# A change to a kernel

A Trainium2 kernel in raw Bass. Each change is traced through the code before it is run; then its result is given, and at the end why.

## The inputs

From the reference program:

~~~python
kernel_name = 'mk_conv_attn_hybrid_d4_conv_nchw512_r4_bdd4ac'
~~~

The reference program's inputs, by name, type and shape:

~~~text
x: float32 [2, 128, 16, 16]
L0_conv_wq: float32 [16, 128]
L0_conv_bq: float32 [16]
L0_conv_wk: float32 [16, 128]
L0_conv_bk: float32 [16]
L0_conv_wv: float32 [128, 128]
L0_conv_bv: float32 [128]
L0_conv_gamma_pos: float32 [1]
L0_conv_gamma_chan: float32 [1]
L0_conv_alpha: float32 [1]
L0_conv_beta: float32 [1]
L1_conv_weight: float32 [128, 128, 3, 3]
L1_conv_bias: float32 [128]
L1_conv_mask_weight: float32 [128]
L1_conv_filter: float32 [128, 1]
L2_attn_W_Q: float32 [128, 128]
L2_attn_b_Q: float32 [128]
L2_attn_W_K: float32 [128, 128]
L2_attn_b_K: float32 [128]
L2_attn_W_V: float32 [128, 128]
L2_attn_b_V: float32 [128]
L2_attn_W_O: float32 [128, 128]
L2_attn_b_O: float32 [128]
L2_ffn_Wr: float32 [8, 128]
L2_ffn_br: float32 [8]
L2_ffn_W1: float32 [8, 128, 256]
L2_ffn_b1: float32 [8, 256]
L2_ffn_W2: float32 [8, 256, 128]
L2_ffn_b2: float32 [8, 128]
L3_attn_l_in_w: float32 [384, 128]
L3_attn_l_in_b: float32 [384]
L3_attn_l_out_w: float32 [128, 128]
L3_attn_l_out_b: float32 [128]
L3_attn_g_in_w: float32 [384, 128]
L3_attn_g_in_b: float32 [384]
L3_attn_g_out_w: float32 [128, 128]
L3_attn_g_out_b: float32 [128]
L3_attn_ffn_w1: float32 [512, 128]
L3_attn_ffn_b1: float32 [512]
L3_attn_ffn_w2: float32 [128, 512]
L3_attn_ffn_b2: float32 [128]
L3_attn_ln1_g: float32 [128]
L3_attn_ln1_b: float32 [128]
L3_attn_ln2_g: float32 [128]
L3_attn_ln2_b: float32 [128]
L3_ffn_gate_w: float32 [128, 16]
L3_ffn_routing_bias: float32 [16]
L3_ffn_w1: float32 [16, 128, 1365]
L3_ffn_w2: float32 [16, 128, 1365]
L3_ffn_w3: float32 [16, 1365, 128]
L3_ffn_sw1: float32 [128, 1365]
L3_ffn_sw2: float32 [128, 1365]
L3_ffn_sw3: float32 [1365, 128]
~~~

## The kernel

This version passes the check below. Parts that the changes do not touch are left out, as marked.

~~~python
from contextlib import ExitStack
import concourse.bass as bass
from concourse import mybir
F32 = mybir.dt.float32
BF16 = mybir.dt.bfloat16
F32R = mybir.dt.float32r
ALU = mybir.AluOpType
ACT = mybir.ActivationFunctionType
AX = mybir.AxisListType
C = 128
B = 2
SIDE = 16
# ... lines 13 to 25 left out
SLOTS = 128
HALF = SLOTS // 2
# ... lines 28 to 30 left out
MIN_PAIRS = 7
MAX_PAIRS = 20
NI = MAX_PAIRS + 2
STEPS3 = 2 * NI
ROW_ID, ROW_WEIGHT, ROW_EXPERT, ROW_W = C, C + 1, C + 1 + K3, C + 1 + 2 * K3
# ... lines 36 to 84 left out
    before = [ROWS4 * v + q + 1 for v in range(u) for q in range(ROWS4) if UNIT_BANKS[v][q] == UNIT_BANKS[u][r]]
# ... lines 86 to 88 left out
def build(nc, x_in, conv_w, taps_w, att_w, experts2_w, b2_w, l3_w, rows_w, sw1_in, sw2_in, sw3_in, w1_in, w2_in, w3_in, sorted_rows, out):
    with ExitStack() as ctx:
        sems = {}
        def sem(name):
            if name not in sems:
                sems[name] = ctx.enter_context(nc.semaphore(name))
            return sems[name]
        def sb(name, shape, dt=F32):
            return ctx.enter_context(nc.sbuf_tensor(name, shape, dt))
# ... lines 98 to 117 left out
        bank = [ctx.enter_context(nc.psum_tensor(f"bank{i}", [128, 512], F32)) for i in range(8)]
# ... lines 119 to 137 left out
        ident = sb("ident", [128, 128])
# ... lines 139 to 155 left out
        blank = sb("blank", [128, ROW_W])
# ... lines 157 to 197 left out
        token_rows = sb("token_rows", [128, NT, ROW_W])
# ... lines 199 to 206 left out
        nothing = sb("nothing", [1, 1])
# ... lines 208 to 245 left out
        p_edge = sb("p_edge", [128, B, EDGE_K])
        p_edgeT = sb("p_edgeT", [128, B, EDGE])
        nmax3 = late("early", [128, NT, HALVES, 128])
        p3 = room("keys", [128, 2, ROWS4, 512])
        o3 = late("early", [128, 2, 512])
        rd3 = sb("rd3", [128, 16])
        ob3 = late("early", [128, B, 2, 2, PIX])
        hf3 = room("keys", [128, FT, N])
        lg3 = sb("lg3", [128, NT, E3])
        m3 = sb("m3", [128, NT])
        NS = len(STREAMS)
        e3 = sb("e3", [128, NT, K3])
        s3 = sb("s3", [128, NT])
        lgm3 = sb("lgm3", [128, NT, K3])
        best = sb("best", [128, NT, 8])
        best_at = sb("best_at", [128, NT, 8], mybir.dt.uint32)
        best_no = token_rows[:, :, ROW_EXPERT:ROW_EXPERT + K3]
        same = room("mixture", [128, NT, K3, E3])
        chosen = sb("chosen", [128, NT, E3])
        chosen_bf = sb("chosen_bf", [128, NT, E3], BF16)
        place = sb("place", [128, NT, K3])
        place_of = sb("place_of", [128, NT, E3])
        pick = sb("pick", [128, 2, NT, SLOTS])
        place_blocks = sb("place_blocks", [128, NT, K3])
        run_base = sb("run_base", [128, NS, RUN])
        in_run = room("mixture", [128, NT * K3, NS * RUN])
        chosen_no = sb("chosen_no", [128, NT * K3])
        row_base = sb("row_base", [128, NT * K3])
        row_no = sb("row_no", [128, NT * K3], mybir.dt.int32)
        halves = sb("halves", [128, E3])
        keys3 = sb("keys3", [128, E3])
        keys_left = sb("keys_left", [128, E3])
        ranked = sb("ranked", [128, E3])
        placed = room("mixture", [128, E3, E3])
        run_key = sb("run_key", [128, NS * RUN])
        run_halves = sb("run_halves", [128, NS, RUN])
        run_expert = sb("run_expert", [128, NS, RUN])
        run_next = sb("run_next", [128, NS, RUN - 1])
        run_end = sb("run_end", [128, NS, RUN])
        reach = room("mixture", [128, NS, NI, RUN - 1])
        moved = room("mixture", [128, NS, NI, RUN - 1])
        past = room("mixture", [128, NS, NI])
        longest = sb("longest", [128, 2])
        plan = sb("plan", [128, 2, 2, NI, 2])
        plan_int = sb("plan_int", [1, 2, 2, NI, 2], mybir.dt.int32)
        pairs = sb("pairs", [128, 2])
        pairs_int = sb("pairs_int", [1, 2], mybir.dt.int32)
        w1 = [[sb(f"w1_0{x}", [128, H_PAD]) for x in range(2)], [late("late", [128, H_PAD]) for x in range(2)]]
        w2 = [[sb(f"w2_0{x}", [128, H_PAD]) for x in range(2)], [late("late", [128, H_PAD]) for x in range(2)]]
        w3 = [[sb(f"w3_0{x}", [128, HT, C]) for x in range(2)], [late("late", [128, HT, C]) for x in range(2)]]
        silu = room("mixture", [128, 2, 512])
        hs = room("mixture", [128, 3, N])
        he = room("mixture", [128, 2, HT, SLOTS])
# ... lines 299 to 304 stand in the diff
        slot_weight = sb("slot_weight", [128, 2])
        slot_weights = sb("slot_weights", [128, K3])
        slot_expert = sb("slot_expert", [128, NI * 2])
        block = ctx.enter_context(nc.Block())
        @block.sync
        def _(sp):
            sp.dma_start(x0[:], x_in.rearrange("b c n -> c b n")).then_inc(sem("x_in"), 16)
            sp.dma_start(rows[:], rows_w.partition_broadcast(128)).then_inc(sem("rows_in"), 16)
            sp.dma_start(taps[:], taps_w).then_inc(sem("taps_in"), 16)
            sp.dma_start(att[:], att_w).then_inc(sem("att_in"), 16)
            sp.dma_start(b2[:], b2_w).then_inc(sem("b2_in"), 16)
            sp.dma_start(l3[:], l3_w).then_inc(sem("l3_in"), 16)
            for p in range(STEPS2):
                sp.dma_start(ew2[p][:], experts2_w[p, :, :]).then_inc(sem(f"ew2_in{p}"), 16)
            sp.wait_ge(sem("masks_made"), 1)
            sp.dma_start(sorted_rows.rearrange("k p w -> p k w"), blank[:].unsqueeze(1).broadcast_to([128, STEPS3, ROW_W]))\
                .then_inc(sem("rows_blank"), 16)
            for e in range(STEPS2, E2):
                p = e % STEPS2
                sp.wait_ge(sem("expert2_mm"), CREDIT + e - STEPS2 + 1)
                sp.dma_start(ew2[p][:], experts2_w[e, :, :]).then_inc(sem(f"ew2_in{p}"), 16)
            def load_up(p, x, a1, a2):
                sp.dma_start(w1[p][x][:, 0:H3], a1).then_inc(sem(f"up_in{p}{x}"), 16)
                sp.dma_start(w2[p][x][:, 0:H3], a2).then_inc(sem(f"up_in{p}{x}"), 16)
            def load_down(p, x, a3):
                sp.dma_start(w3[p][x][:, :, :].rearrange("p t d -> p (t d)"), a3).then_inc(sem(f"down_in{p}{x}"), 16)
            load_up(0, 0, sw1_in, sw2_in)
            load_down(0, 0, sw3_in)
            def up_weights(e):
                return (w1_in[bass.ds(e, 1), :, :].rearrange("e c h -> c (e h)"),
                        w2_in[bass.ds(e, 1), :, :].rearrange("e c h -> c (e h)"))
            def down_weights(e):
                return w3_in[bass.ds(e, 1), :, :].rearrange("e p h -> p (e h)")
            def expert(k, x):
                return sp.value_load(plan_int[0:1, 0, x, :, :].rearrange("a i l -> a (i l)")[:, bass.ds(k, 1)],
                                     min_val=0, max_val=E3 - 1)
            def is_other(k, x):
                return sp.value_load(plan_int[0:1, 1, x, :, :].rearrange("a i l -> a (i l)")[:, bass.ds(k, 1)],
                                     min_val=0, max_val=1)
            sp.wait_ge(sem("plan_ready"), 1)
            first = [expert(0, x) for x in range(2)]
            for x in range(2):
                load_up(1, x, *up_weights(first[x]))
            for x in range(2):
                load_down(1, x, down_weights(first[x]))
            second = [expert(1, x) for x in range(2)]
            load_up(0, 1, *up_weights(second[1]))
            load_down(0, 1, down_weights(second[1]))
            sp.wait_ge(sem("sb_mm"), HT)
# ... lines 354 to 364 stand in the diff
                sp.wait_ge(sem("b3_mm"), 3 * k)
                load_rows(p, k)
                for x in range(2):
                    with sp.If(other[x] > 0):
                        load_up(p, x, *up_weights(e[x]))
                    with sp.If(other[x] < 1):
                        sp.sem_inc(sem(f"up_in{p}{x}"), 32)
                sp.wait_ge(sem("down_mm"), k + 1)
                sp.sem_inc(sem("down_seen"), 1)
                for x in range(2):
                    with sp.If(other[x] > 0):
                        load_down(p, x, down_weights(e[x]))
                    with sp.If(other[x] < 1):
                        sp.sem_inc(sem(f"down_in{p}{x}"), 16)
            sp.wait_ge(sem("pairs_ready"), 1)
            n_pairs = sp.value_load(pairs_int[0:1, 0:1], min_val=MIN_PAIRS, max_val=MAX_PAIRS)
            with sp.Fori(1, n_pairs) as i:
                load_step(1, 2 * i)
                load_step(0, 2 * i + 1)
            single = sp.value_load(pairs_int[0:1, 1:2], min_val=0, max_val=1)
            with sp.If(single > 0):
                load_step(1, 2 * n_pairs)
            with sp.If(single < 1):
                load_rows(1, 2 * n_pairs)
            sp.wait_ge(sem("out_ready"), 1)
            sp.dma_start(out.rearrange("b c n -> c b n"), outT[:]).then_inc(sem("out_stored"), 16)
            sp.wait_ge(sem("out_stored"), 16)
        @block.gpsimd
        def _(pool):
            def select(out, pattern, base, mult, op, fill):
                return nc.gpsimd.affine_select(out=out, in_=out, compare_op=op, fill=fill, base=base, pattern=pattern,
                                               channel_multiplier=mult)
            made = [0]
            def make(ins):
                made[0] += 1
                ins.then_inc(sem("pool_step"), 1)
                pool.wait_ge(sem("pool_step"), made[0])
            nc.gpsimd.memset(ones_bf[:], 1.0).then_inc(sem("ones_bf_made"), 1)
            make(nc.gpsimd.memset(ident[:], 0.0))
            make(select(ident[:], [[-1, 128]], 0, 1, ALU.not_equal, 1.0))
            make(nc.gpsimd.memset(eps[:], EPS))
            nc.gpsimd.memset(ones[:], 1.0).then_inc(sem("ident_made"), 1)
            nc.gpsimd.memset(pad[:], 0.0).then_inc(sem("pad_made"), 1)
            g = group_mean[:].rearrange("p (g c) -> p g c", c=GROUP)
            make(nc.gpsimd.memset(group_mean[:], 1.0 / GROUP))
            make(select(g, [[-GROUP, C // GROUP], [0, GROUP]], 0, 1, ALU.is_ge, 0.0))
            make(select(g, [[GROUP, C // GROUP], [0, GROUP]], GROUP - 1, -1, ALU.is_ge, 0.0))
            nc.gpsimd.iota(ramp[:], pattern=[[1, SIDE]], base=1, channel_multiplier=0,
                           allow_small_or_imprecise_dtypes=True).then_inc(sem("group_made"), 1)
            g = head_block[:].rearrange("p (g c) -> p g c", c=HD)
            make(nc.gpsimd.memset(head_block[:], 1.0))
            make(select(g, [[-HD, HEADS], [0, HD]], 0, 1, ALU.is_ge, 0.0))
            make(select(g, [[HD, HEADS], [0, HD]], HD - 1, -1, ALU.is_ge, 0.0))
# ... lines 418 to 434 left out
            make(nc.gpsimd.tensor_copy(ident_bf[:], ident[:]))
# ... lines 436 to 444 left out
            make(nc.gpsimd.iota(stream_at[:], pattern=[[HALF, 2], [SLOTS, 2], [0, RUN]], base=0, channel_multiplier=0,
# ... lines 446 to 451 left out
            pool.sem_inc(sem("masks_made"), 1)
# ... lines 453 to 461 left out
            pool.sem_inc(sem("values_made"), 1)
# ... lines 463 to 466 left out
            pool.sem_inc(sem("values_made"), 1)
            pool.wait_ge(sem("rows_blank"), 16)
            pool.wait_ge(sem("row_no_ready"), 1)
            every_row = sorted_rows.rearrange("k p w -> (k p) w")
            for t in range(NT):
                for c in range(K3):
                    at = t * K3 + c
                    nc.gpsimd.indirect_dma_start(every_row, bass.IndirectOffsetOnAxis(ap=row_no[:, at:at + 1], axis=0),
                                                 token_rows[:, t, :], None).then_inc(sem("rows_sorted"), 16)
        @block.tensor
        def _(pe):
            mm = nc.tensor.matmul
            tr = nc.tensor.transpose
# ... lines 480 to 483 left out
            pe.sem_inc(sem("expert2_mm"), CREDIT)
            pe.sem_inc(sem("down_mm"), 1)
            pe.sem_inc(sem("scatter_mm"), 1)
            pe.sem_inc(sem("b3_mm"), len(GROUPS))
# ... lines 488 to 495 left out
            for t in range(NT):
                last = tr(bank[3][:, 128 * t:128 * t + 128], xf[:, 128 * t:128 * t + 128], ident[:])
# ... lines 498 to 515 left out
            for b in range(B):
                keep_warm(7, WARM_ATTEND0[b])
                pe.wait_ge(sem("p0_ready"), 4 * b + 4)
                for j in range(2):
                    for t in range(2):
                        last = tr(bank[b][:, j * PIX + 128 * t:j * PIX + 128 * t + 128],
                                  p0[:, b, t, 128 * j:128 * j + 128], ident[:])
                last.then_inc(sem("p0T_mm"), 1)
            pe.wait_ge(sem("pc_ready"), B)
            for b in range(B):
                last = tr(bank[2][:, C * b:C * b + C], pc[:, b, :], ident[:])
# ... lines 527 to 545 left out
            def turn_x2(b):
                pe.wait_ge(sem("x2_ready"), b + 1)
                for t in range(2):
                    last = tr(bank[7 if b else 3][:, 128 * t:128 * t + 128], x2[:, b, 128 * t:128 * t + 128], ident[:])
# ... lines 550 to 560 left out
            def ln_transpose(k, b, spare):
                keep_warm(spare, WARM_NORM[k])
                for t in range(NT):
                    pe.wait_ge(sem("y_ready"), NT * turn_of(k) + t + 1)
                    tr(bank[b + t // 2][:, 128 * (t % 2):128 * (t % 2) + 128], y[k][:, t, :], ident[:]).then_inc(sem("yT_mm"), 1)
# ... lines 566 to 584 left out
            for t in range(NT):
                pe.wait_ge(sem("kqb_ready"), t // 2 + 1)
                last = mm(bank[1][:, 128 * t:128 * t + 128], kqb[:, t // 2, :], ident[:], start=False,
# ... lines 588 to 590 left out
            for b in range(B):
                pe.wait_ge(sem("ek_ready"), b + 1)
                for t in range(2):
                    last = tr(bank[3][:, (2 * b + t) * 128:(2 * b + t) * 128 + 128], ek[:, b, 128 * t:128 * t + 128],
                              ident[:])
# ... lines 596 to 605 left out
            for t in range(NT):
                last = tr(bank[3][:, 128 * t:128 * t + 128], eq[:, t, :], ident[:])
# ... lines 608 to 619 left out
            for t in range(NT):
                last = mm(bank[7][:, 128 * t:128 * t + 128],
                          rden2[:, t, :, :].rearrange("p h c -> p (h c)"), ident[:],
# ... lines 623 to 665 left out
            for t in range(NT):
                last = tr(bank[0][0:E2, 128 * t:128 * t + 128], comb2[:, t, :], ident[:])
# ... lines 668 to 706 left out
            def score(to, s, half, r, one, other, n, first):
                rows4 = slice(32 * r, 32 * r + 32)
                return mm(to, one[s][half][rows4, first[0]:first[0] + 128], other[s][half][rows4, first[1]:first[1] + n],
# ... lines 710 to 736 left out
            def turn_maxima(s, half):
# ... lines 738 to 741 left out
                for t in range(NT):
                    last = tr(bank[5 if s else half][:, 128 * t:128 * t + 128], nmax3[:, t, half, :], ident[:])
# ... lines 744 to 779 left out
            def turn_edges():
                pe.wait_ge(sem("edge3_ready"), B)
                for b in range(B):
                    last = tr(bank[7][0:EDGE_K, 128 + EDGE * b:128 + EDGE * b + EDGE], p_edge[0:EDGE, b, :],
                              ident[0:EDGE, 0:EDGE])
# ... lines 785 to 800 left out
            def attend_local(u, a):
# ... lines 802 to 810 left out
                for w, (start, first, end) in enumerate(WINDOWS):
                    for i in range(ROWS4):
# ... lines 813 to 815 left out
                        else:
                            part = 128 * (w + a) - start
                            keys, p = slice(0, 128), p3[:, u % 2, i, part + first:part + end]
                        last = mm(to[r:r + 32, a * PIX + first:a * PIX + end], vl[keys, b * len(WINDOWS) + w, h, :], p,
# ... lines 820 to 878 left out
                images_product(bank[1 + f], c3("ffn1")[:, 128 * f:128 * f + 128], LN_MID3).then_inc(sem("ff3_mm"), 1)
            for b in range(B):
                for f in range(FT):
                    pe.wait_ge(sem("hf3_ready"), f + 1)
                    for t in range(2):
                        token = b * PIX + 128 * t
                        last = mm(bank[0 if b else 6][:, 128 * t:128 * t + 128], hf3[:, f, token:token + 128],
                                  c3("ffn2")[:, C * f:C * f + C], start=(f == 0 and t == 0),
                                  stop=(f == FT - 1 and t == 1), skip_group_check=True)
                last.then_inc(sem("ffn3_mm"), 1)
            keep_warm(1, WARM_NORM[LN_END3])
            pe.wait_ge(sem("lmv_ready"), LN_FFN3 + 1)
            for q in range(NT):
                mm(bank[7][:, 128 * q:128 * q + 128], t5[:, q, :], ident[:], start=(q == 0), stop=False,
                   skip_group_check=True)
            ln_transpose(LN_FFN3, 5, spare=1)
            yt = yT[LN_FFN3]
            for t in range(NT):
                wait_turned(LN_FFN3, t // 2)
                last = mm(bank[4][:, E3 * t:E3 * t + E3], yt[:, 128 * t:128 * t + 128], c3("gate"), start=True, stop=True)
            last.then_inc(sem("route_mm"), 1)
            def shared_up(t):
                if t >= 2:
                    pe.wait_ge(sem("hs_ready"), t - 1)
                if t == 0:
                    pe.wait_ge(sem("up_in00"), 32)
                mm(bank[t % 2][:, :], w1[0][0][:, 128 * t:128 * t + 128], yt[:], start=True, stop=True)\
                    .then_inc(sem("sa_mm"), 1)
                mm(bank[2 + t % 2][:, :], w2[0][0][:, 128 * t:128 * t + 128], yt[:], start=True, stop=True)\
                    .then_inc(sem("sb_mm"), 1)
            def shared_down(t):
                m = 128 if t < HT - 1 else H_LAST
                if t == 0:
                    pe.wait_ge(sem("down_in00"), 16)
                pe.wait_ge(sem("hs_ready"), t + 1)
                return mm(bank[7][:, :], w3[0][0][0:m, t, :], hs[0:m, t % 3, :], start=False, stop=False,
                          skip_group_check=True)
            def places():
                pe.wait_ge(sem("chosen_ready"), 1)
                flat = chosen_bf[:].rearrange("p t e -> p (t e)")
                mm(bank[6][:, 0:NT * E3], earlier_bf[:], flat, start=True, stop=False, skip_group_check=True)
                for t in range(NT - 1):
                    mm(bank[6][:, E3 * (t + 1):E3 * NT].rearrange("p (t e) -> p t e", e=E3), ones_bf[:],
                       chosen_bf[:, t, :].unsqueeze(1).broadcast_to([128, NT - 1 - t, E3]),
                       start=False, stop=False, skip_group_check=True)
                for t in range(NT):
                    last = mm(bank[6][:, E3 * NT:E3 * NT + E3], ones_bf[:], chosen_bf[:, t, :],
                              start=False, stop=(t == NT - 1), skip_group_check=True)
                last.then_inc(sem("places_mm"), 1)
            def gather_first(k):
                pe.wait_ge(sem("pick_ready"), 2 * k + 2)
                for t in range(NT):
# ... lines 931 to 939 stand in the diff
            for t in range(HT):
                shared_up(t)
                if t == 1:
                    places()
                if t == HT - 1:
                    for k in range(2):
                        gather_first(k)
                if t >= 1:
                    shared_down(t - 1).then_inc(sem("shared_down"), 1)
# ... lines 949 to 956 stand in the diff
                    count = uses + (p == 0 and x == 0)
                    pe.wait_ge(sem(f"up_in{p}{x}"), 32 * count)
                pe.wait_ge(sem("xe_ready"), k + 1)
                for g, (t0, t1) in enumerate(GROUPS):
                    slot = (3 * (1 - p) + g) % 2
                    pe.wait_ge(sem("he_ready"), 3 * k + g + 1)
                    for w, b, name in ((w1, slot, "a3_mm"), (w2, 2 + slot, "b3_mm")):
                        for t in range(t0, t1):
                            for x in range(2):
                                to = SLOTS * (t - t0) + HALF * x
                                for r in (0, HALF):
                                    last = mm(bank[b][r:r + HALF, to:to + HALF],
                                              w[p][x][:, 128 * t + r:128 * t + r + HALF],
# ... lines 970 to 977 stand in the diff
                for x in range(2):
                    pe.wait_ge(sem(f"down_in{p}{x}"), 16 * (uses + (p == 0 and x == 0)))
                for t in range(HT):
                    for g, (t0, _) in enumerate(GROUPS):
                        if t == t0:
                            pe.wait_ge(sem("he_ready"), CREDIT + 3 * k + g + 1)
                    m = 128 if t < HT - 1 else H_LAST
                    for x in range(2):
                        r = HALF * x
                        last = mm(bank[5][r:r + HALF, 0:C], he[0:m, p, t, r:r + HALF], w3[p][x][0:m, t, :],
                                  start=(t == 0), stop=(t == HT - 1), tile_position=(0, r))
                last.then_inc(sem("down_mm"), 1)
            n_pairs = pe.value_load(pairs_int[0:1, 0:1], min_val=MIN_PAIRS, max_val=MAX_PAIRS)
            with pe.Fori(0, n_pairs) as i:
                compute(1, 2 * i, i + 1)
                compute(0, 2 * i + 1, i + 1)
            single = pe.value_load(pairs_int[0:1, 1:2], min_val=0, max_val=1)
            with pe.If(single > 0):
                compute(1, 2 * n_pairs, n_pairs + 1, last_step=True)
                pe.wait_ge(sem("ye_ready"), 2 * n_pairs + 2)
                scatter(1).then_inc(sem("out_mm"), 1)
            with pe.If(single < 1):
                pe.wait_ge(sem("ye_ready"), 2 * n_pairs + 1)
                scatter(0).then_inc(sem("out_mm"), 1)
        @block.scalar
        def _(act):
            nc.scalar.dma_start(conv[:], conv_w).then_inc(sem("conv_in"), 16)
            act.wait_ge(sem("ident_made"), 1)
            nc.scalar.activation(nothing[:], ones[0:1, 0:1], ACT.Exp).then_inc(sem("table_loaded"), 1)
            act.wait_ge(sem("table_loaded"), 1)
            act.sem_inc(sem("h2_ready"), 2 * CREDIT)
            def copy(dst, src):
                return nc.scalar.activation(dst, src, ACT.Copy)
            act.wait_ge(sem("conv_in"), 16)
            act.wait_ge(sem("project0_mm"), 1)
            nc.scalar.activation(q0[:], bank[0][0:C8, :], ACT.Identity, bias=cc("bq")[0:C8, :]).then_inc(sem("qk0_ready"), 1)
            act.wait_ge(sem("project0_mm"), 3)
            copy(x0T[:].rearrange("p t c -> p (t c)"), bank[3][:, :]).then_inc(sem("x0T_ready"), 1)
            for b in range(B):
                act.wait_ge(sem("nmax0_ready"), b + 1)
                for t in range(2):
                    nc.scalar.activation(p0[:, b, t, :], bank[4 + b][:, PIX * t:PIX * t + PIX], ACT.Exp,
                                         bias=nmax0[:, b, t:t + 1], accum_out=sum0[:, b, t:t + 1])\
                        .then_inc(sem("exp0"), 1)
            act.wait_ge(sem("minc_ready"), 1)
            for b in range(B):
                nc.scalar.activation(pc[:, b, :], bank[6][:, C * b:C * b + C], ACT.Exp, bias=minc[:, b:b + 1], scale=-1.0,
                                     accum_out=sumc[:, b:b + 1]).then_inc(sem("expc"), 1)
            for b in range(B):
                act.wait_ge(sem("p0T_mm"), b + 1)
                copy(p0T[:, b, :, :].rearrange("p t n -> p (t n)"), bank[b][:, :]).then_inc(sem("p0T_ready"), 1)
            nc.scalar.activation(nothing[:], ones[0:1, 0:1], ACT.Abs_reciprocal_sqrt).then_inc(sem("table_loaded"), 1)
# ... lines 1030 to 1126 left out
            def activate(p, k):
                for g, (t0, t1) in enumerate(GROUPS):
                    slot = (3 * (1 - p) + g) % 2
                    n = SLOTS * (t1 - t0)
# ... lines 1131 to 1139 left out
            n_pairs = act.value_load(pairs_int[0:1, 0:1], min_val=MIN_PAIRS, max_val=MAX_PAIRS)
            with act.Fori(0, n_pairs) as i:
# ... lines 1142 to 1144 left out
            with act.If(single > 0):
                activate(1, 2 * n_pairs)
        @block.vector
        def _(dve):
# ... lines 1149 to 1152 left out
            def note(ins):
                done[0] += 1
                ins.then_inc(sem("dve_step"), 1)
            def settle(ins=None):
                if ins is not None:
                    note(ins)
                dve.wait_ge(sem("dve_step"), done[0])
            def flat(x):
                return x.rearrange("p a b -> p (a b)")
            dve.sem_inc(sem("y2_added"), CREDIT)
            dve.sem_inc(sem("he_ready"), CREDIT)
            dve.sem_inc(sem("ye_ready"), 1)
            dve.sem_inc(sem("spread_ready"), 1)
            dve.wait_ge(sem("conv_in"), 16)
            note(tt(mix[:, 0:1], cc("alpha"), cc("gamma_pos"), ALU.mult))
            note(tt(mix[:, 1:2], cc("beta"), cc("gamma_chan"), ALU.mult))
            note(stt(mix[:, 2:3], cc("alpha"), 1.0, cc("beta"), ALU.add, ALU.add))
            settle(stt(mask_w[:], cc("filter"), 1.0, cc("mask_weight"), ALU.is_equal, ALU.mult))
            note(ts(mask_w[:], mask_w[:], -2.0 / (SIDE - 1), None, ALU.mult))
            dve.wait_ge(sem("project0_mm"), 2)
            ts(k0[:], bank[1][0:C8, :], cc("bk")[0:C8, :], None, ALU.add).then_inc(sem("qk0_ready"), 1)
            dve.wait_ge(sem("rows_in"), 16)
# ... lines 1175 to 1197 left out
            for b in range(B):
# ... lines 1199 to 1201 left out
                note(nc.vector.bn_aggr(gmv[:, b, :], gst[:, b, :]))
            settle()
            dve.sem_inc(sem("moments_ready"), 1)
            dve.wait_ge(sem("group_made"), 1)
            for b in range(B):
                grid = x1[:, b, :].rearrange("p (h w) -> p h w", h=SIDE)
                note(nc.vector.tensor_reduce(sums[:, 0, b, :], grid, AX.X, ALU.add))
                note(nc.vector.tensor_reduce(sums[:, 1, b, :], grid.rearrange("p h w -> p w h"), AX.X, ALU.add))
            dve.wait_ge(sem("group_mm"), 1)
            note(tt(gdev[:], gmv[:, :, 0], bank[0][:, 0:B], ALU.subtract))
# ... lines 1212 to 1214 left out
            note(nc.vector.tensor_reduce(total[:], sums[:, 0, :, :], AX.X, ALU.add))
# ... lines 1216 to 1220 left out
            note(stt(total[:], gm[:], -float(PIX), total[:], ALU.mult, ALU.add))
            note(stt(moment[:], gm[:].unsqueeze(1).broadcast_to([128, 2, B]), -float(SIDE * sum(range(SIDE + 1))),
# ... lines 1223 to 1230 left out
            for b in range(B):
                note(ts(gn[:, b, :, :].rearrange("p h w -> p (h w)"), x1[:, b, :], gm[:, b:b + 1], gr[:, 2, b:b + 1],
                        ALU.subtract, ALU.mult))
            r = gr[:, 2, :]
            note(tt(moment[:], moment[:], r.unsqueeze(1).broadcast_to([128, 2, B]), ALU.mult))
# ... lines 1236 to 1245 left out
            note(ts(dist[:, 0, :, :], dist[:, 0, :, :], mask_w[:], 1.0, ALU.mult, ALU.add))
# ... lines 1247 to 1259 left out
            def measure(k, src, tiles, gain=None):
                for t in tiles:
                    note(nc.vector.bn_stats(lst[:, t, :], src(t)))
# ... lines 1263 to 1265 left out
                if tiles[-1] == NT - 1:
                    last.then_inc(sem("lmv_ready"), 1)
                    dve.wait_ge(sem("lmv_ready"), k + 1)
                    note(ts(lve[:, k, :], lmv[:, k, :, 1], EPS, None, ALU.add))
                else:
                    settle(last)
                if gain is not None:
                    for t in tiles:
                        note(stt(z3[:, t, :], src(t), lmv[:, k, t, 0:1], gain, ALU.subtract, ALU.mult))
            def normalise(k, src, gain=None, shift=None, out=None, measured=0):
# ... lines 1276 to 1279 left out
                for t in range(NT):
# ... lines 1281 to 1287 left out
                    else:
                        note(ins)
# ... lines 1290 to 1328 left out
            note(tt(t2[:], t2[:], row("bO", NT), ALU.add))
# ... lines 1330 to 1347 left out
            def compare(x, cmp, n):
                other = x[:].unsqueeze(2).broadcast_to([128, NT, n, n])
                own = x[:].unsqueeze(3).broadcast_to([128, NT, n, n])
                note(tt(tiles(cmp[:, 0, :, :], n), other, own, ALU.is_gt))
# ... lines 1352 to 1370 left out
            for part in (spread, ye_hi, ye_lo):
                note(ts(part[:, 0, :], slot_no[:, 0:part.shape[2]], 0.0, None, ALU.mult))
            with dve.Fori(0, E2 // STEPS2) as i:
                for p in range(STEPS2):
# ... lines 1375 to 1377 left out
                    for t in range(NT):
                        last = stt(t4[:, t, :], bank[2 + p % 2][:, 128 * t:128 * t + 128],
                                   comb2[:, t, bass.ds(e, 1)], t4[:, t, :], ALU.mult, ALU.add)
                    last.then_inc(sem("t4_added"), 1)
                    dve.wait_ge(sem("t4_added"), e + 2)
                    dve.sem_inc(sem("y2_added"), 1)
# ... lines 1384 to 1464 left out
            note(tt(u3[:], u3[:], row("l_out_b", NT), ALU.add))
# ... lines 1466 to 1475 left out
            note(tt(t4[:], t4[:], row("ln2_b", NT), ALU.add))
# ... lines 1477 to 1486 left out
            for t in range(NT):
                note(nc.vector.max(best[:, t, :], lg3[:, t, :]))
# ... lines 1489 to 1491 left out
            def choose_experts():
                for t in range(NT):
                    note(nc.vector.max_index(best_at[:, t, :], best[:, t, :], lg3[:, t, :]))
                settle()
                settle(nc.vector.tensor_copy(best_no, best_at[:, :, 0:K3]))
                note(nc.vector.tensor_copy(chosen_no[:].rearrange("p (t c) -> p t c", c=K3), best_at[:, :, 0:K3]))
# ... lines 1498 to 1507 left out
            def weigh():
# ... lines 1509 to 1511 left out
                note(tt(token_rows[:, :, ROW_WEIGHT:ROW_WEIGHT + K3], e3[:],
                        s3[:].unsqueeze(2).broadcast_to([128, NT, K3]), ALU.mult))
            def find_places():
# ... lines 1515 to 1522 left out
                note(stt(place[:], place_blocks[:], float(2 * SLOTS - HALF), place[:], ALU.mult, ALU.add))
            def choose_first(k, x):
                e = dve.value_load(plan_int[0:1, 0, x, 0, k:k + 1], min_val=0, max_val=E3 - 1)
                tt(pick[:, k, :, HALF * x:HALF * x + HALF], slot_no[:, 0:HALF].unsqueeze(1).broadcast_to([128, NT, HALF]),
                   place_of[:, :, bass.ds(e, 1)].broadcast_to([128, NT, HALF]), ALU.is_equal).then_inc(sem("pick_ready"), 1)
            def copy_first(k):
                dve.wait_ge(sem("first_rows_mm"), k + 1)
                nc.vector.tensor_copy(slot_rows[:, 1 - k, :], bank[5 + k][:, 0:ROW_W]).then_inc(sem("first_rows_in"), 1)
            def find_rows():
                settle(tt(run_base[:], run_end[:], run_halves[:], ALU.subtract))
                settle(stt(run_base[:], run_base[:], float(2 * SLOTS), stream_at[:], ALU.mult, ALU.add))
                settle(tt(in_run[:], chosen_no[:].unsqueeze(2).broadcast_to([128, NT * K3, NS * RUN]),
                          flat(run_expert[:]).unsqueeze(1).broadcast_to([128, NT * K3, NS * RUN]), ALU.is_equal))
                settle(tt(in_run[:], in_run[:], flat(run_base[:]).unsqueeze(1).broadcast_to([128, NT * K3, NS * RUN]),
                          ALU.mult))
                settle(nc.vector.tensor_reduce(row_base[:], in_run[:], AX.X, ALU.add))
                tt(row_no[:], row_base[:], flat(place[:]), ALU.add).then_inc(sem("row_no_ready"), 1)
            def rank_experts():
                dve.wait_ge(sem("places_mm"), 1)
                settle(ts(halves[:], bank[6][:, E3 * NT:E3 * NT + E3], 1.0 / HALF, (HALF - 1) / (2.0 * HALF), ALU.mult, ALU.add))
                settle(ts(halves[:], halves[:], ROUND, ROUND, ALU.add, ALU.subtract))
                settle(stt(keys3[:], halves[:], float(E3), minus_expert[:], ALU.mult, ALU.add))
                settle(nc.vector.max(ranked[:, 0:8], keys3[:]))
                settle(nc.vector.match_replace(keys_left[:], ranked[:, 0:8], keys3[:], -float(2 * E3)))
                settle(nc.vector.max(ranked[:, 8:E3], keys_left[:]))
                settle(tt(placed[:], order[:], ranked[:].unsqueeze(1).broadcast_to([128, E3, E3]), ALU.mult))
                settle(nc.vector.tensor_reduce(run_key[:], placed[:], AX.X, ALU.add))
            def lay_runs():
                n, k = flat(run_halves[:]), flat(run_expert[:])
                settle(ts(n, run_key[:], 1.0 / E3, (E3 - 1) / (2.0 * E3), ALU.mult, ALU.add))
                settle(ts(n, n, ROUND, ROUND, ALU.add, ALU.subtract))
                note(stt(k, n, float(E3), run_key[:], ALU.mult, ALU.subtract))
                note(nc.vector.tensor_copy(run_end[:, :, 0], run_halves[:, :, 0]))
                settle(tt(run_end[:, :, 1], run_halves[:, :, 0], run_halves[:, :, 1], ALU.add))
                note(tt(run_next[:], run_expert[:, :, 1:RUN], run_expert[:, :, 0:RUN - 1], ALU.subtract))
                settle(tt(run_end[:, :, 2], run_end[:, :, 1], run_halves[:, :, 2], ALU.add))
                note(tt(run_end[:, :, 3], run_end[:, :, 2], run_halves[:, :, 3], ALU.add))
                settle(tt(reach[:], slot_no[:, 0:NI].unsqueeze(1).unsqueeze(3).broadcast_to([128, NS, NI, RUN - 1]),
                          run_end[:, :, 0:RUN - 1].unsqueeze(2).broadcast_to([128, NS, NI, RUN - 1]), ALU.is_ge))
            def by_stream(q):
                return plan[:, q, :, :, :].rearrange("p x i l -> p x l i")
            def streams(v):
                return v.rearrange("p (x l) i -> p x l i", x=2)
            def plan_experts():
                settle(tt(moved[:], reach[:], run_next[:].unsqueeze(2).broadcast_to([128, NS, NI, RUN - 1]), ALU.mult))
                settle(nc.vector.tensor_reduce(past[:], moved[:], AX.X, ALU.add))
                settle(tt(by_stream(0), streams(past[:]), streams(run_expert[:, :, 0:1]).broadcast_to([128, 2, 2, NI]),
                          ALU.add))
                settle(tt(plan[:, 1, :, 1:NI, :], plan[:, 0, :, 1:NI, :], plan[:, 0, :, 0:NI - 1, :], ALU.not_equal))
                settle(nc.vector.tensor_copy(plan_int[:].rearrange("p q x i l -> p (q x i l)"),
                                             plan[0:1, :, :, :, :].rearrange("p q x i l -> p (q x i l)")))
                dve.sem_inc(sem("plan_ready"), 1)
            def count_pairs():
                for x in range(2):
                    part = slice(HALF * x, HALF * x + HALF)
                    note(nc.vector.tensor_copy(slot_expert[part, :], plan[part, 0, x, :, :].rearrange("p i l -> p (i l)")))
                settle(tt(longest[:], run_end[:, 0:2, RUN - 1], run_end[:, 2:4, RUN - 1], ALU.max))
                note(stt(pairs[:, 0:1], longest[:, 0:1], -1.0, longest[:, 1:2], ALU.add, ALU.max))
# ... lines 1581 to 1591 stand in the diff
            def spread_slots(p, k):
# ... lines 1593 to 1599 stand in the diff
                    n = SLOTS * (t1 - t0)
                    dve.wait_ge(sem("b3_mm"), len(GROUPS) + 3 * k + g + 1)
                    dve.wait_ge(sem("silu_ready"), 3 * k + g + 1)
                    tt(he[:, p, t0:t1, :].rearrange("p t s -> p (t s)"), bank[2 + slot][:, 0:n], silu[:, slot, 0:n],
                       ALU.mult).then_inc(sem("he_ready"), 1)
# ... lines 1605 to 1611 stand in the diff
            note(nc.vector.memset(plan[:, 1, :, 0:1, :], 0.0))
            choose_experts()
            weigh()
            shared(0)
            rank_experts()
            shared(1)
            lay_runs()
            shared(2)
            plan_experts()
            shared(3)
            find_places()
            shared(4)
            find_rows()
            shared(5)
            count_pairs()
            for k in range(2):
                for x in range(2):
                    choose_first(k, x)
                    shared(6 + 2 * k + x)
            for k in range(2):
# ... lines 1632 to 1644 stand in the diff
    import numpy as np
    a = {k: np.asarray(v) for k, v in inputs.items()}
    def pack(at, n, parts):
        out = np.zeros((128, n), np.float32)
        for name, (first, count) in at.items():
            v = parts[name]
            out[0:v.shape[0], first:first + count] = v
        return out
    def col(v, n=1):
        return v.reshape(n, -1).T
    def scalar(v):
        return np.broadcast_to(v.reshape(1, 1), (128, 1))
    conv = pack(CONV_AT, CONV_N, {
        "wq": a["L0_conv_wq"].T, "wk": a["L0_conv_wk"].T, "wv": a["L0_conv_wv"].T,
        "bq": col(a["L0_conv_bq"]), "bk": col(a["L0_conv_bk"]),
        "gamma_pos": scalar(a["L0_conv_gamma_pos"]), "gamma_chan": scalar(a["L0_conv_gamma_chan"]),
        "alpha": scalar(a["L0_conv_alpha"]), "beta": scalar(a["L0_conv_beta"]),
        "conv_bias": col(a["L1_conv_bias"]), "mask_weight": col(a["L1_conv_mask_weight"]),
        "filter": a["L1_conv_filter"].reshape(C, 1)})
    att = pack(ATT_AT, ATT_N, {
        "WQ": a["L2_attn_W_Q"].T, "WK": a["L2_attn_W_K"].T, "WV": a["L2_attn_W_V"].T, "WO": a["L2_attn_W_O"].T,
        "bQ": col(a["L2_attn_b_Q"]), "bK": col(a["L2_attn_b_K"]), "Wr": a["L2_ffn_Wr"].T})
    experts2 = np.concatenate([
        a["L2_ffn_W1"], a["L2_ffn_W2"].reshape(E2, 2, 128, C).transpose(0, 2, 1, 3).reshape(E2, 128, 2 * C),
        a["L2_ffn_b1"].reshape(E2, 2, 128).transpose(0, 2, 1)], axis=2)
    def spread_heads(v):
        out = np.zeros((2, 4, 32, v.shape[1]), np.float32)
        out[:, :, 0:HD, :] = v.reshape(2, 4, HD, v.shape[1])
        return out.reshape(2, 128, v.shape[1]).transpose(1, 0, 2).reshape(128, 2 * v.shape[1])
    def by_halves(v):
        return spread_heads(v).reshape(128, 2, v.shape[1]).transpose(2, 1, 0).reshape(v.shape[1], 2 * 128)
    parts = {"ffn1": a["L3_attn_ffn_w1"].T,
             "ffn2": a["L3_attn_ffn_w2"].T.reshape(FT, 128, C).transpose(1, 0, 2).reshape(128, FT * C),
             "ffn_b1": col(a["L3_attn_ffn_b1"], FT), "gate": a["L3_ffn_gate_w"]}
    for s in "gl":
        w, b = a[f"L3_attn_{s}_in_w"], a[f"L3_attn_{s}_in_b"]
        parts |= {f"{s}_in": np.concatenate([by_halves(w[0:C]), by_halves(w[C:2 * C]), w[2 * C:].T], axis=1),
                  f"{s}_out": spread_heads(a[f"L3_attn_{s}_out_w"].T), f"{s}_bq": spread_heads(b[0:C].reshape(C, 1)),
                  f"{s}_bk": spread_heads(b[C:2 * C].reshape(C, 1))}
    l3 = pack(L3_AT, L3_N, parts)
    def by_partition(w):
        tall = np.zeros((w.shape[0], HT * 128, C), np.float32)
        tall[:, 0:H3, :] = w
        return tall.reshape(w.shape[0], HT, 128, C).transpose(0, 2, 1, 3).reshape(w.shape[0], 128, HT * C)
    rows = {"bv": "L0_conv_bv", "bV": "L2_attn_b_V", "bO": "L2_attn_b_O", "br": "L2_ffn_br", "g_out_b": "L3_attn_g_out_b",
            "l_out_b": "L3_attn_l_out_b", "ffn_b2": "L3_attn_ffn_b2", "ln1_g": "L3_attn_ln1_g",
            "ln1_b": "L3_attn_ln1_b", "ln2_g": "L3_attn_ln2_g", "ln2_b": "L3_attn_ln2_b",
            "routing_bias": "L3_ffn_routing_bias"}
    return {
        "x": a["x"].reshape(B, C, PIX),
        "conv": conv,
        "taps": a["L1_conv_weight"].transpose(1, 2, 3, 0).reshape(C, 9, C),
# ... lines 1697 to 1705 left out
def kernel(**inputs):
# ... lines 1707 to 1713 left out
    sorted_rows = nc.dram_tensor("sorted_rows", (STEPS3, SLOTS, ROW_W), F32, kind="Internal").ap()
    build(nc, *args, sorted_rows, out)
    got = run_bass_kernel_spmd(nc, [arrays], core_ids=[0])
    return got.results[0]["out"].reshape(B, C, SIDE, SIDE)
~~~

## The check

Each version is built for the chip and then run in the instruction-level simulator with its race detector on. The run must end, and the outputs must be finite and agree with the reference within bounds. A version can fail by a data race, a semaphore race, a deadlock, NaN or inf, wrong values, a read of memory that it has not written, or a refusal by the build. The simulator fills memory that was never written with NaN and refuses most reads of bytes that still belong to an earlier tile. The race detector takes semaphore waits and drains, with what follows from them, as order. Queue order serves between TensorE's matmuls and transposes, except in the row-tile case below; on another engine it does not order a compute instruction's write after an earlier compute instruction's read, whatever the distance. It also counts as data races, when nothing orders them, two engines on one PSUM bank and 32-partition quadrant, reads included; two matmuls from different row tiles of one tiling mode into one bank and quadrant; and two Pool instructions in which different Q7 cores both read or both write the same 16 partitions, the cores being counted from each operand's start partition. A wait on an engine's compute instruction covers its earlier compute instructions. Most reads of SBUF or PSUM bytes last written under another tensor's name are refused, padding included.

## Change 1, to the kernel above

~~~diff
--- before.py
+++ after.py
@@ -299,6 +299,7 @@
         xe = room("mixture", [128, 2, SLOTS])
         outT = room("mixture", [128, B, PIX])
         slot_rows = sb("slot_rows", [128, 2, ROW_W])
+        slot_blocks = sb("slot_blocks", [128, 2, C])
         spread = sb("spread", [128, 2, N], F32R)
         ye_hi = sb("ye_hi", [128, 2, C], F32R)
         ye_lo = sb("ye_lo", [128, 2, C], F32R)
@@ -354,11 +355,17 @@
             load_up(0, 0, *up_weights(second[0]))
             sp.wait_ge(sem("down_mm"), 2)
             load_down(0, 0, down_weights(second[0]))
+            def load_blocks(p, rows_of):
+                for j in range(C // 32):
+                    sp.dma_start(slot_blocks[32 * j:32 * j + 32, p, :].rearrange("s (i c) -> s i c", c=32),
+                                 rows_of[:, 32 * j:32 * j + 32].rearrange("(i s) c -> s i c", s=32))\
+                        .then_inc(sem(f"rows_in{p}"), 16)
             def load_rows(p, k):
                 sp.wait_ge(sem("spread_ready"), k)
                 sp.wait_ge(sem("rows_sorted"), 16 * NT * K3)
-                sp.dma_start(slot_rows[:, p, :], sorted_rows[bass.ds(k, 1), :, :].rearrange("k p w -> (k p) w"))\
-                    .then_inc(sem(f"rows_in{p}"), 16)
+                rows_of = sorted_rows[bass.ds(k, 1), :, :].rearrange("k p w -> (k p) w")
+                load_blocks(p, rows_of)
+                sp.dma_start(slot_rows[:, p, C:ROW_W], rows_of[:, C:ROW_W]).then_inc(sem(f"rows_in{p}"), 16)
             def load_step(p, k):
                 e = [expert(k, x) for x in range(2)]
                 other = [is_other(k, x) for x in range(2)]
@@ -931,9 +938,8 @@
                     last = mm(bank[5 + k][:, 0:ROW_W], pick[:, k, t, :], token_rows[:, t, :], start=(t == 0),
                               stop=(t == NT - 1))
                 last.then_inc(sem("first_rows_mm"), 1)
-            def turn_rows(p, k, uses):
-                pe.wait_ge(sem(f"rows_in{p}"), 16 * uses)
-                tr(bank[4][:, 0:SLOTS], slot_rows[:, p, 0:C], ident[:]).then_inc(sem("xe_mm"), 1)
+            def turn_rows(p):
+                tr(bank[4 if p else 6][:, 0:SLOTS], slot_rows[:, p, 0:C], ident[:]).then_inc(sem("xe_mm"), 1)
             def scatter(p):
                 mm(bank[7][:, :], ye_hi[:, p, :], spread[:, p, :], start=False, stop=False, skip_group_check=True)
                 return mm(bank[7][:, :], ye_lo[:, p, :], spread[:, p, :], start=False, stop=False, skip_group_check=True)
@@ -949,8 +955,9 @@
             pe.wait_ge(sem("values_made"), 2)
             pe.wait_ge(sem("first_rows_in"), 2)
             for p in range(2):
-                pe.sem_inc(sem(f"rows_in{p}"), 16)
-            turn_rows(1, 0, 1)
+                pe.sem_inc(sem(f"rows_in{p}"), 16 * (C // 32 + 1))
+            for p in range(2):
+                turn_rows(1 - p)
             shared_down(HT - 1).then_inc(sem("down_mm"), 1)
             def compute(p, k, uses, last_step=False):
                 for x in range(2):
@@ -970,8 +977,6 @@
                                               xe[:, p, HALF * x:HALF * x + HALF], start=True, stop=True,
                                               tile_position=(0, r))
                         last.then_inc(sem(name), 1)
-                if not last_step:
-                    turn_rows(1 - p, k + 1, uses + (p == 0))
                 pe.wait_ge(sem("ye_ready"), k + 1)
                 pe.wait_ge(sem("spread_ready"), k + 1)
                 scatter(1 - p).then_inc(sem("scatter_mm"), 1)
@@ -1581,11 +1586,14 @@
                 settle(tt(pairs[:, 1:2], longest[:, 0:1], longest[:, 1:2], ALU.is_gt))
                 settle(nc.vector.tensor_copy(pairs_int[:], pairs[0:1, :]))
                 dve.sem_inc(sem("pairs_ready"), 1)
-            def copy_tokens(p, k, first=False):
-                dve.wait_ge(sem("xe_mm"), k + 1)
-                if not first:
+            def copy_tokens(p, k, uses=1, first=False):
+                if first:
+                    dve.wait_ge(sem("xe_mm"), 1)
+                    nc.vector.tensor_copy(xe[:, p, :], bank[4][:, 0:SLOTS])
+                else:
                     dve.wait_ge(sem("ye_ready"), k)
-                nc.vector.tensor_copy(xe[:, p, :], bank[4][:, 0:SLOTS])
+                    dve.wait_ge(sem(f"rows_in{p}"), 16 * (C // 32 + 1) * uses)
+                    nc.vector.transpose(xe[:, p, :], slot_blocks[:, p, :])
                 stt(slot_weights[:], slot_rows[:, p, ROW_EXPERT:ROW_EXPERT + K3], slot_expert[:, bass.ds(k, 1)],
                     slot_rows[:, p, ROW_WEIGHT:ROW_WEIGHT + K3], ALU.is_equal, ALU.mult,
                     accum_out=slot_weight[:, p:p + 1]).then_inc(sem("xe_ready"), 1)
@@ -1593,7 +1601,7 @@
                 dve.wait_ge(sem("scatter_mm"), k + 1)
                 ts(spread[:, p, :], slot_no[:, 1:N + 1], slot_rows[:, p, ROW_ID:ROW_ID + 1], None, ALU.is_equal)\
                     .then_inc(sem("spread_ready"), 1)
-            def multiply(p, k, last_step=False):
+            def multiply(p, k, uses, last_step=False):
                 dve.wait_ge(sem("down_mm"), k + 1)
                 for g, (t0, t1) in enumerate(GROUPS):
                     slot = (3 * (1 - p) + g) % 2
@@ -1605,7 +1613,7 @@
                     if g == 0:
                         spread_slots(p, k)
                 if not last_step:
-                    copy_tokens(1 - p, k + 1)
+                    copy_tokens(1 - p, k + 1, uses + (p == 0))
                 dve.wait_ge(sem("ye_hi_ready"), k + 1)
                 stt(ye_lo[:, p, :], bank[5][:, 0:C], slot_weight[:, p:p + 1], ye_hi[:, p, :], ALU.mult, ALU.subtract)\
                     .then_inc(sem("ye_ready"), 1)
@@ -1632,13 +1640,16 @@
                 copy_first(k)
             shared(10)
             copy_tokens(1, 0, first=True)
+            dve.wait_ge(sem("xe_mm"), 2)
+            note(nc.vector.transpose(slot_blocks[:, 0, :], bank[6][:, 0:SLOTS]))
+            settle()
             n_pairs = dve.value_load(pairs_int[0:1, 0:1], min_val=MIN_PAIRS, max_val=MAX_PAIRS)
             with dve.Fori(0, n_pairs) as i:
-                multiply(1, 2 * i)
-                multiply(0, 2 * i + 1)
+                multiply(1, 2 * i, i + 1)
+                multiply(0, 2 * i + 1, i + 1)
             single = dve.value_load(pairs_int[0:1, 1:2], min_val=0, max_val=1)
             with dve.If(single > 0):
-                multiply(1, 2 * n_pairs, last_step=True)
+                multiply(1, 2 * n_pairs, n_pairs + 1, last_step=True)
             dve.wait_ge(sem("out_mm"), 1)
             nc.vector.tensor_copy(flat(outT[:]), bank[7][:, :]).then_inc(sem("out_ready"), 1)
 def launch_arrays(inputs):
~~~

### Trace

1. Hunks in order.
- Allocation: `slot_blocks`, [128, 2, 128] F32, 1,024 bytes per partition.
- Sync: `load_rows` now issues four `load_blocks` DMAs into `slot_blocks[32j:32j+32, p, :]` plus one into `slot_rows[:, p, C:ROW_W]`, all on `rows_in{p}`.
- TensorE: `turn_rows(p)` loses its wait and writes bank 4 (p=1) or bank 6 (p=0).
- TensorE prologue: the seed on `rows_in{p}` becomes 80; both halves are turned.
- `compute`: the per-step `turn_rows` is removed.
- Vector `copy_tokens`: the first trip copies bank 4; later trips wait on `rows_in{p}` and use `nc.vector.transpose` from `slot_blocks` to `xe`.
- `multiply` gains `uses`; the prologue fills `slot_blocks[:, 0, :]` from bank 6.

2. Is the block layout right? The DMA destination `"s (i c) -> s i c"` with c=32 puts element (s, i, c) at partition 32j+s, column 32i+c. The source `rows_of[:, 32 * j:32 * j + 32].rearrange("(i s) c -> s i c", s=32)` supplies row 32i+s, channel 32j+c. So `slot_blocks[32j+s, 32i+c] = rows[32i+s, 32j+c]`: blocks already sit in their exchanged positions, untransposed inside. The Trainium skill's VectorE page says the DVE transpose gives a 4×4 grid of independently transposed 32×32 blocks. Then `xe[32j+c, 32i+s] = rows[32i+s, 32j+c]`, which is xe[channel, slot]. Example: slot 70, channel 5 has i=2, s=6, j=0, c=5; it is stored at partition 6, column 69, and transposed to partition 5, column 70. Correct.

3. Is the prologue consistent? `copy_first(1)` fills `slot_rows[:, 0, :]`, and `turn_rows(0)` puts [channel, slot] in bank 6. `nc.vector.transpose(slot_blocks[:, 0, :], bank[6][:, 0:SLOTS])` transposes each block, and `copy_tokens(0, 1, ...)` does it again. Two blockwise transposes cancel, so xe[:, 0] equals bank 6. Correct, and `settle()` orders the first before the second.

4. Operand legality. DMA shapes are [32, 4, 32] on both sides; the SBUF side steps partitions in dim 0 only, and later dims stay inside the row, as the DMA rules require. Runs are 32 floats. The tail DMA is [128, ROW_W-C] on both sides. Both transposes start at partition 0; one reads PSUM, which VectorE may do, with a single PSUM input, and both write SBUF. `slot_blocks` is F32 through the default of `sb`; the default dtype of `room` is in a left-out line, while `xe` is multiplied against F32 `w1`. The Trainium skill does not state a 4-byte limit for this transpose. Growth is 1 KiB; the total cannot be formed.

5. Bank conflicts. Could `turn_rows(0)` overwrite bank 6 while `copy_first(1)` reads it? TensorE first executes `pe.wait_ge(sem("first_rows_in"), 2)`, so both copies are complete. Earlier Vector reads of bank 6 by `rank_experts` precede that copy, so the same wait covers them. During `copy_tokens(1, 0, first=True)` Vector reads bank 4 while TensorE may write bank 6: different banks. Bank 6 is read after `xe_mm` ≥ 2, which counts the second transpose. The printed main loop uses banks 0 to 3, 5 and 7; bank 6 is not written again there. Both transposes use full tiles, so no row-tile pair is formed.

6. Counts on `rows_in{p}`. C // 32 + 1 = 5, so a load contributes 5·16 = 80, matching the seed and the wait.
- i=0: `multiply(1, 0, 1)` calls `copy_tokens(0, 1, 1)`: `rows_in0` ≥ 80, met by the seed.
- `multiply(0, 1, 1)` calls `copy_tokens(1, 2, 2)`: `rows_in1` ≥ 160, seed plus the load of k=2.
- i=3: k=7 waits `rows_in0` ≥ 320: seed plus k=3, 5, 7. k=8 waits `rows_in1` ≥ 400: seed plus 2, 4, 6, 8.
- Last i=n-1: k=2n waits 80(n+1). Loads 2 to 2n-2 are n-1, the tail load for `single` of either value makes n, and the seed n+1.
Each branch supplies it: `load_step(1, 2 * n_pairs)` or `load_rows(1, 2 * n_pairs)`.

7. Semaphore race: can a later load meet an earlier wait? `load_rows(p, k)` waits `spread_ready` ≥ k. That semaphore starts at 1, and `spread_slots(p, j)` raises it to j+2; k therefore requires j = k-2. Vector issues that after waiting for row k-2. For `rows_in0` ≥ 80, load k=3 needs `spread_slots(0, 1)`, which follows the wait. For `rows_in1` ≥ 160, load k=4 needs `spread_slots(1, 2)`, again later. The five DMAs of one load share a semaphore, but the target is the full sum, so no partial completion meets it.

8. DMA overwrites. `slot_blocks[:, p, :]` for row k replaces row k-2. Its reader is the transpose in `copy_tokens(p, k-2)`, earlier on Vector than `spread_slots(p, k-2)`, and a wait on the latter covers it. The same increment covers reads of `slot_rows[:, p, C:ROW_W]` by `stt` and `ts`. TensorE reads columns 0:C once in the prologue, and DMAs now write only C onward, so those bytes are disjoint. The prologue's Vector write of `slot_blocks[:, 0, :]` also precedes `spread_slots(0, 1)`, hence load k=3.

9. Waits lost with the removed `turn_rows`. Formerly `xe_mm` told Vector that TensorE had passed the up matmuls of step k. Is the write to `xe[:, 1-p]` in `multiply(p, k)` still after the matmuls of step k-1 that read it? Before it, Vector waits `sem("b3_mm"), len(GROUPS) + 3 * k + g + 1` for every g, which are step-k matmuls, later on TensorE than step k-1. Covered. `slot_weight[:, 1-p]` is guarded as before: `dve.wait_ge(sem("ye_ready"), k)` with argument k+1 waits for `ye_lo` of step k-1. The `xe_ready` increment is still on the `stt` after the transpose, so TensorE's wait covers both.

10. First reads. `copy_tokens(0, 1)` reads `slot_blocks[:, 0, :]`, fully written in the prologue, and `slot_rows[:, 0, :]`, written by `copy_first(1)` with completion carried through `first_rows_in`, TensorE and `xe_mm`. `slot_blocks[:, 1, :]` is first read at k=2, after four DMAs covering partitions 0 to 127 and all 128 columns. The DRAM source is protected by `sp.wait_ge(sem("rows_sorted"), 16 * NT * K3)`, ahead of all five DMAs, and that scatter itself waited for `rows_blank`.

11. Deadlock: Vector now stalls directly on load k+1 inside `multiply(p, k)`. The load needs `spread_ready` ≥ k+1, reached by `spread_slots(1-p, k-1)`, and `b3_mm` ≥ 3(k+1), reached after step k-1's groups (3 + 3k). Sync must first finish `load_step(k)`, which needs `down_mm` ≥ k+1. With initial 1, shared 1 and one per step, that is step k-2 completed. None depends on the stalled Vector instruction. TensorE can take step k's up matmuls because `xe_ready` ≥ k+1 was set in `multiply(k-1)`, and its down matmuls because `he_ready` is raised before `copy_tokens`. No cycle.

12. Weighing: layout, counts and overwrite order all close. The riskiest new access is the four-DMA refill of `slot_blocks[:, p, :]` over a block Vector read two steps earlier, closed by `sp.wait_ge(sem("spread_ready"), k)`. What remains is unseen: the SBUF total and the builder's own check on the transpose. The forecast is that the version passes.

Verdict before the run: it passes the check (chance of passing: 85 in 100).

### Result

The version passed the check. It also gave the right result on a Trainium2 chip.

## Why change 1 passed

A near version failed with a data race:

~~~text
PsumBankConflict: PSUM bank conflict (core 0): DVE READ(bank4) and the earlier PE WRITE(bank4) both use PSUM bank 4, partitions 0-31, and nothing orders them: the earlier instruction is PE instruction #714 and engine DVE is only synchronized with PE instructions through #713.
Prior Instruction I-1820 :  PE Matmult out=[dt.float32@bank4_set:[[512, 128], [1, 128]]] in=[dt.float32@ident_set:[[128, 128], [1, 128]], dt.float32@slot_rows_set:[[274, 128], [1, 128]]] start_tensor_calc=True stop_tensor_calc=True is_transpose=True tile_size=(128, 128) tile_position=(0, 0)  update:S[xe_mm]++1
[cut]
~~~

From that version to this one:

~~~diff
--- before.py
+++ after.py
@@ -940,5 +940,5 @@
                 last.then_inc(sem("first_rows_mm"), 1)
             def turn_rows(p):
-                tr(bank[4][:, SLOTS * p:SLOTS * p + SLOTS], slot_rows[:, p, 0:C], ident[:]).then_inc(sem("xe_mm"), 1)
+                tr(bank[4 if p else 6][:, 0:SLOTS], slot_rows[:, p, 0:C], ident[:]).then_inc(sem("xe_mm"), 1)
             def scatter(p):
                 mm(bank[7][:, :], ye_hi[:, p, :], spread[:, p, :], start=False, stop=False, skip_group_check=True)
@@ -1590,5 +1590,5 @@
                 if first:
                     dve.wait_ge(sem("xe_mm"), 1)
-                    nc.vector.tensor_copy(xe[:, p, :], bank[4][:, SLOTS * p:SLOTS * p + SLOTS])
+                    nc.vector.tensor_copy(xe[:, p, :], bank[4][:, 0:SLOTS])
                 else:
                     dve.wait_ge(sem("ye_ready"), k)
@@ -1642,5 +1642,5 @@
             copy_tokens(1, 0, first=True)
             dve.wait_ge(sem("xe_mm"), 2)
-            note(nc.vector.transpose(slot_blocks[:, 0, :], bank[4][:, 0:SLOTS]))
+            note(nc.vector.transpose(slot_blocks[:, 0, :], bank[6][:, 0:SLOTS]))
             settle()
             n_pairs = dve.value_load(pairs_int[0:1, 0:1], min_val=MIN_PAIRS, max_val=MAX_PAIRS)
~~~

The easiest place to break is the prologue, where two PE transposes are issued in sequence with no wait between them: `for p in range(2): turn_rows(1 - p)`. Vector's first copy waits only for `sem("xe_mm"), 1`, the first transpose, so the second may run while that copy reads. The line that keeps this right is `tr(bank[4 if p else 6][:, 0:SLOTS], ...)`. The second transpose goes to bank 6, and Vector reads bank 6 only after `dve.wait_ge(sem("xe_mm"), 2)`.

The near version put both transposes in bank 4, at columns `SLOTS * p`. Its message names PE #714, a transpose of `slot_rows` updating `xe_mm`, against a DVE read synchronized only through #713. That read is likely the `tensor_copy` after the wait for 1, since the later read of bank 4 waits for 2. Disjoint columns do not help. The deciding rule is in the stated check and on the PSUM page: two engines on one bank and 32-partition quadrant conflict, reads included.

Reusing bank 6 is safe against earlier Vector reads because TensorE first waits `pe.wait_ge(sem("first_rows_in"), 2)`, raised by both `copy_first` copies. This version also gave the right result on a chip; the near version on a chip is not run.

The trace in hindsight. Step 5 decided it: it named the overlap of Vector's bank 4 read with the second transpose and closed it by the separate bank and `xe_mm` ≥ 2. The near version's failure is exactly that overlap. The recounts hold: 16·5 = 80 per load, 320 at k=7, 400 at k=8, and 80(n+1) at k=2n. Step 4 left the dtype of `room` and the SBUF sum to left-out lines, and step 12 left the builder's check on the transpose open; the build and the pass settle these for this version.

To carry over. When one PSUM hand-off becomes two back-to-back TensorE writes, check that the reader released by the first increment does not share a bank and quadrant with the second write; separate columns are not enough.
